# A change to a kernel

A Trainium2 kernel in raw Bass. Each change is traced through the code before it is run; then its result is given, and at the end why.

## The inputs

From the reference program:

~~~python
kernel_name = 'mk_early_fusion_d4_tok_img1024_r4_90a0c4'
~~~

The reference program's inputs, by name, type and shape:

~~~text
x: float32 [8, 256, 256, 1]
txt: float32 [8, 77, 256]
L0_tok_Wa: float32 [1024, 1]
L0_tok_ba: float32 [1]
L0_tok_Wd1: float32 [3072, 3]
L0_tok_bd1: float32 [3]
L0_tok_Wd2: float32 [12288, 3]
L0_tok_bd2: float32 [3]
L0_tok_Wd3: float32 [49152, 3]
L0_tok_bd3: float32 [3]
L0_attn_ln_g: float32 [256]
L0_attn_ln_b: float32 [256]
L0_attn_Wq: float32 [256, 256]
L0_attn_bq: float32 [256]
L0_attn_Wk: float32 [256, 256]
L0_attn_bk: float32 [256]
L0_attn_Wv: float32 [256, 256]
L0_attn_bv: float32 [256]
L0_ffn_wf: float32 [256, 256]
L0_ffn_uf: float32 [256, 256]
L0_ffn_bf: float32 [256]
L0_ffn_wi: float32 [256, 256]
L0_ffn_ui: float32 [256, 256]
L0_ffn_bi: float32 [256]
L0_ffn_wc: float32 [256, 256]
L0_ffn_uc: float32 [256, 256]
L0_ffn_bc: float32 [256]
L0_ffn_wo: float32 [256, 256]
L0_ffn_uo: float32 [256, 256]
L0_ffn_bo: float32 [256]
L0_ffn_in_c: float32 [256]
L1_attn_w_qkva: float32 [768, 256]
L1_attn_gamma: float32 [256]
L1_ffn_qweights: int32 [6, 256, 256]
L1_ffn_scales: float32 [6, 256, 16]
L1_ffn_biases: float32 [6, 256]
L1_ffn_lora_a: float32 [6, 32, 256]
L1_ffn_lora_b: float32 [6, 256, 32]
L1_ffn_ln_gamma: float32 [3, 256]
L1_ffn_ln_beta: float32 [3, 256]
L2_attn_Wq: float32 [256, 256]
L2_attn_bq: float32 [256]
L2_attn_Wk: float32 [256, 256]
L2_attn_bk: float32 [256]
L2_attn_Wv: float32 [256, 256]
L2_attn_bv: float32 [256]
L2_ffn_Wr: float32 [256, 8]
L2_ffn_br: float32 [8]
L2_ffn_W1: float32 [8, 256, 1024]
L2_ffn_W2: float32 [8, 1024, 256]
L3_attn_Wq: float32 [128, 1024]
L3_attn_Wk: float32 [128, 256]
L3_attn_Wv: float32 [128, 256]
L3_attn_Wo: float32 [1024, 256]
L3_attn_q_phase_angle: float32 [16]
L3_attn_alibi_log_slopes: float32 [16]
L3_ffn_W_sw: float32 [256, 8]
L3_ffn_b_sw: float32 [8]
L3_ffn_W1: float32 [8, 256, 1024]
L3_ffn_b1: float32 [8, 1024]
L3_ffn_W2: float32 [8, 1024, 256]
L3_ffn_b2: float32 [8, 256]
~~~

## The kernel

This version passes the check below. Parts that the changes do not touch are left out, as marked.

~~~python
from contextlib import ExitStack
import concourse.bass as bass
from concourse import mybir
F32 = mybir.dt.float32
F32R = mybir.dt.float32r
BF16 = mybir.dt.bfloat16
I32 = mybir.dt.int32
U32 = mybir.dt.uint32
ALU = mybir.AluOpType
ACT = mybir.ActivationFunctionType
AX = mybir.AxisListType
B = 8
T = 333
TT = 111
NT = 3
NTILES = B * NT
D = 256
# ... lines 18 to 21 left out
E = 8
# ... lines 23 to 32 left out
        sb = lambda name, shape, dt=F32: ctx.enter_context(nc.sbuf_tensor(name, shape, dt))
# ... lines 34 to 43 left out
        sb = lambda name, shape: ctx.enter_context(self.nc.sbuf_tensor(name, shape, F32))
        self.cols = sb("cols", [128, len(CNAMES), KT])
        self.rows = sb("rows", [TT, len(RNAMES), D])
# ... lines 47 to 75 left out
        sb = lambda name, shape, dt=F32: ctx.enter_context(nc.sbuf_tensor(name, shape, dt))
# ... lines 77 to 94 left out
        ps = ctx.enter_context(nc.psum_tensor("ps_gate", [128, 512], F32))
# ... lines 96 to 98 left out
        dots_done, summed, z_ready, exp_done, image_ready, group_ready = (
            sem(n) for n in ("dots_done", "summed", "z_ready", "exp_done", "image_ready", "group_ready"))
# ... lines 101 to 261 left out
def attention16(nc, sh, fills):
    H, DH = 16, 16
    NPAIR = 8
    NS = NPAIR * NT
    TE = T + 1
    HIGH = -4096
    AHEAD = 9
    with ExitStack() as ctx:
        sb = lambda name, shape, dt=F32: ctx.enter_context(nc.sbuf_tensor(name, shape, dt))
        pb = lambda name: ctx.enter_context(nc.psum_tensor(name, [128, 512], F32))
        pb2 = lambda name: ctx.enter_context(nc.psum_tensor(name, [128, 2, 512], F32))
# ... lines 273 to 288 left out
        PT = [sb(f"PT{i}", [TT, 2, NT, T]) for i in range(2)]
# ... lines 290 to 295 left out
        psS = [pb2(f"psS{i}") for i in range(2)]
        psT = pb2("psT")
        psO, psM = pb("psO"), pb("psM")
# ... lines 299 to 305 left out
        qt = lambda a: slice(a * TT, (a + 1) * TT)
        START = [("x", 0), ("x", 1), ("qk", 0), ("qk", 1), ("qk", 2), ("qk", 3), ("v", 0), ("v", 1), ("most", 0)]
        N0 = len(START)
        AT = [(1, "x", 0), (2, "x", 1), (3, "qk", 0), (4, "qk", 1), (5, "most", 1), (6, "ot", 3), (7, "qk", 2),
              (8, "qk", 3), (9, "ot", 0), (11, "most", 2), (12, "v", 0), (13, "v", 1), (15, "ot", 1), (17, "most", 3),
              (21, "ot", 2), (23, "most", 0)]
        before = lambda kind, j: (kind, j) == ("ot", 3)
# ... lines 313 to 318 left out
        def pieces(b, p, step, first, last):
            of = lambda kind, j: (b - 1, 1 - p) if before(kind, j) else (b, p) if own(kind, j) else (b + 1, 1 - p)
            return [(kind, j, *of(kind, j), begin(b) + n) for n, (at, kind, j) in enumerate(listed(first, last))
                    if at == step]
# ... lines 323 to 334 left out
        def some(n):
            return not isinstance(n, int) or n > 0
        def of(b, p, s):
            return (b, p, s) if s < NS else (b + 1, 1 - p, s - NS)
# ... lines 339 to 493 left out
            def piece(kind, j, b, p, n):
                if kind == "x":
                    act.wait_ge(piece_done, n + 1)
                    s_.activation(xT[:, j, :], psM[:, 0:T], ACT.Identity, bias=sh.col("a_b", j),
                                  scale=sh.col("a_g", j)).then_inc(piece_out, 1)
                if kind == "qk":
                    act.wait_ge(piece_done, n + 1)
                    if some(4 * b + j - 1):
                        act.wait_ge(low_ready, 4 * b + j - 1)
                    bias, scale = (bq4[:, j // 2:j // 2 + 1], DH ** -0.5) if j % 2 == 0 else (sh.col("a_bk", j // 2), 1.0)
                    s_.activation(raw[j % 2][:, :], psM[:, 0:T], ACT.Identity, bias=bias,
                                  scale=scale).then_inc(piece_out, 1)
# ... lines 506 to 511 left out
            def out(b, g):
                act.wait_ge(pv_done, NPAIR * b + 2 * g + 2)
                s_.activation(oS[:, :], psO[:, 0:T], ACT.Copy).then_inc(o_out, 1)
# ... lines 515 to 560 left out
            def scores(b, p, s):
                jp, t = s // NT, s % NT
                if t == 0 and jp % 4 == 0:
                    for n in (jp // 2, jp // 2 + 1):
                        pe.wait_ge(stack_in[n], 128 * (b + 1))
                if some(NS * b + s - 1):
                    pe.wait_ge(max_done, NS * b + s - 1)
                for half in range(2):
                    ph = slice(64 * half, 64 * half + 64)
                    r = mm(psS[s % 2][0:TT, half, 0:TE], qs[p][ph, jp, qt(t)], ks[p][ph, jp, :], start=True, stop=True)
                r.then_inc(s_done, 1)
# ... lines 572 to 584 left out
            def values(b, p, s):
                jp, a = s // NT, s % NT
                pe.wait_ge(exp_done, NS * b + s + 1)
                if s % 6 == 0 and some(4 * b + jp // 2):
                    pe.wait_ge(o_out, 4 * b + jp // 2)
                for half in range(2):
                    h = 2 * jp + half
                    at = 32 * (h % 4)
                    r = mm(psO[at:at + 32, 0:T], vS[p][:, a, h, :], PT[jp % 2][:, half, a, :], start=a == 0,
                           stop=a == NT - 1)
                if a == NT - 1:
                    r.then_inc(pv_done, 1)
# ... lines 597 to 619 left out
def recurrence(nc, sh):
    with ExitStack() as ctx:
        sb = lambda name, shape, dt=F32: ctx.enter_context(nc.sbuf_tensor(name, shape, dt))
        pb = lambda name: ctx.enter_context(nc.psum_tensor(name, [128, 512], F32))
# ... lines 624 to 631 left out
        ps = [pb(f"r_ps{i}") for i in range(8)]
# ... lines 633 to 637 left out
        qt = lambda a: slice(a * TT, (a + 1) * TT)
        GATES = (("f_wf", "f_uf", "f_bf"), ("f_wi", "f_ui", "f_bi"), ("f_wc", "f_uc", "f_bc"))
# ... lines 640 to 713 left out
            def turn(b):
                pe.wait_ge(xn_ready, b + 1)
                pe.wait_ge(xT_ready, 2 * b)
                for k in range(KT):
                    for t in range(NT):
                        r = nc.tensor.transpose(ps[6 + k][:, qt(t)], xn[:, t, 128 * k:128 * k + 128],
                                                sh.ident[0:TT, 0:TT])
                    r.then_inc(t_done, 1)
# ... lines 722 to 773 left out
        sb = lambda name, shape, dt=F32: ctx.enter_context(nc.sbuf_tensor(name, shape, dt))
        pb = lambda name: ctx.enter_context(nc.psum_tensor(name, [128, 512], F32))
# ... lines 776 to 781 left out
        psA = [pb(f"s_psA{i}") for i in range(2)]
# ... lines 783 to 785 left out
        scaled, xn_ready, t_done, xT_ready, a_done, a_out, k_done, q_done, y_ready, back_done, h_added = (
            sem("s_" + n) for n in ("scaled", "xn_ready", "t_done", "xT_ready", "a_done", "a_out", "k_done",
                                    "q_done", "y_ready", "back_done", "h_added"))
        block = ctx.enter_context(nc.Block())
        qt = lambda a: slice(a * TT, (a + 1) * TT)
# ... lines 791 to 846 left out
            def turn(b, p):
                pe.wait_ge(xn_ready, b + 1)
                pe.wait_ge(h_added, b - 1 if not isinstance(b, int) or b > 0 else 0)
                for k in range(KT):
                    for t in range(NT):
                        r = nc.tensor.transpose(psT[k][:, qt(t)], xn[p][:, t, 128 * k:128 * k + 128],
                                                sh.ident[0:TT, 0:TT])
                    r.then_inc(t_done, 1)
# ... lines 855 to 883 left out
        sb = lambda name, shape, dt=F32: ctx.enter_context(nc.sbuf_tensor(name, shape, dt))
# ... lines 885 to 897 left out
def quantised(nc, sh, pre):
    with ExitStack() as ctx:
        sb = lambda name, shape, dt=F32: ctx.enter_context(nc.sbuf_tensor(name, shape, dt))
        pb = lambda name: ctx.enter_context(nc.psum_tensor(name, [128, 512], F32))
# ... lines 902 to 912 left out
        scaled, lora_done, w_ready, x_ready, t_done, xT_ready, y_done, y_out, stats_ready, y_scaled, g_ready, begun, copied = (
# ... lines 914 to 916 left out
        qt = lambda a: slice(a * TT, (a + 1) * TT)
# ... lines 918 to 944 left out
        def _(dve):
# ... lines 946 to 961 left out
            for n in range(PASSES):
# ... lines 963 to 973 left out
                def body(b, p, has_next, n=n, first=first, norm=norm):
                    if not first and (not isinstance(b, int) or b < B - 2):
                        dve.wait_ge(t_done, B * n + b + 1)
# ... lines 977 to 996 left out
        def _(act):
            s = nc.scalar
            for n in range(PASSES):
                def turn_out(b, p, n=n):
                    act.wait_ge(t_done, B * n + b + 1)
                    for k in range(KT):
# ... lines 1003 to 1005 left out
                        else:
                            r = s.activation(xT[p][:, k, :], src, ACT.Gelu, bias=sh.col(f"q_b{n // 2}", k),
                                             scale=sh.col(f"q_g{n // 2}", k))
# ... lines 1009 to 1011 left out
        def _(pe):
            mm = nc.tensor.matmul
# ... lines 1014 to 1022 left out
            for n in range(PASSES):
                def turn(b, p, n=n):
                    pe.wait_ge(copied if n % 2 == 0 else x_ready, B * (n // 2) + b + 1)
                    pe.wait_ge(xT_ready, B * n + b - 1 if n > 0 or not isinstance(b, int) or b > 0 else 0)
                    for k in range(KT):
                        for t in range(NT):
                            r = nc.tensor.transpose(psT[p][k][:, qt(t)], xn[p][:, t, 128 * k:128 * k + 128],
                                                    sh.ident[0:TT, 0:TT])
                    r.then_inc(t_done, 1)
# ... lines 1032 to 1043 left out
def masked_attention(nc, sh, ins, experts):
    NP = 9
    LOWEST = -3.4028234663852886e38
    with ExitStack() as ctx:
        sb = lambda name, shape, dt=F32: ctx.enter_context(nc.sbuf_tensor(name, shape, dt))
        pb = lambda name: ctx.enter_context(nc.psum_tensor(name, [128, 512], F32))
# ... lines 1050 to 1052 left out
        qT = [sb(f"m_qT{i}", [128, KT, T]) for i in range(2)]
        kT = [sb(f"m_kT{i}", [128, KT, T]) for i in range(2)]
        vS = [sb(f"m_vS{i}", [TT, NT, D]) for i in range(2)]
        mask = sb("m_mask", [TT, 5 * TT])
        Sm = [sb(f"m_S{i}", [TT, T]) for i in range(2)]
        P = [sb(f"m_P{i}", [TT, T]) for i in range(2)]
        PT = [sb(f"m_PT{i}", [TT, NT, TT]) for i in range(2)]
        mx, nm, su, rec = (sb("m_" + n, [TT, 2]) for n in ("mx", "nm", "su", "rec"))
        bq = sb("m_bq", [128, KT])
        ps_tmp = sb("m_tmp", [TT, 2, NTILES])
        psM = [pb(f"m_psM{i}") for i in range(2)]
        psV = pb("m_psV")
        psS = [pb(f"m_psS{i}") for i in range(2)]
        psP = [pb(f"m_psP{i}") for i in range(2)]
        psO = pb("m_psO")
        (scaled, consts, xn_ready, piece_done, piece_out, v_done, v_out, s_done, max_done, exp_done, t_done, pt_done,
         pv_done, h_added, row_begun) = (sem("m_" + n) for n in (
# ... lines 1070 to 1072 left out
        qt = lambda a: slice(a * TT, (a + 1) * TT)
# ... lines 1074 to 1084 left out
        def _(dve):
# ... lines 1086 to 1100 left out
            def body(b, p, has_next):
                def row_max(u):
                    i = (p + u) % 2
                    dve.wait_ge(s_done, NT * b + u + 1)
                    dve.wait_ge(exp_done, NT * b + (u - 1 if u >= 1 else 0))
                    dve.sem_inc(row_begun, 1)
                    at = (2 - u) * TT
# ... lines 1108 to 1110 left out
                    v.tensor_scalar(nm[:, i:i + 1], mx[:, i:i + 1], -1.0, None, ALU.mult).then_inc(max_done, 1)
                def turned(u):
                    i = (p + u) % 2
                    dve.wait_ge(t_done, NT * b + u + 1)
                    dve.wait_ge(pv_done, NT * b + (u - 1 if u >= 1 else 0))
                    v.tensor_copy(PT[i][:, :, :], psP[i][0:TT, 0:T].rearrange("k (a q) -> k a q", a=NT)).then_inc(pt_done, 1)
                def combine(u):
# ... lines 1118 to 1120 left out
                    dve.wait_ge(pv_done, NT * b + u + 1)
                    hh = sh.h[:, 3 * b + u, :]
                    v.scalar_tensor_tensor(hh, psO[0:TT, 0:D], rec[:, i:i + 1], hh, ALU.mult, ALU.add).then_inc(h_added, 1)
                row_max(0)
                if has_next:
                    dve.wait_ge(piece_done, 6 * b + 2)
# ... lines 1127 to 1144 left out
        def _(act):
            s = nc.scalar
            act.wait_ge(consts, 2)
            def piece(b, p, k):
                act.wait_ge(piece_done, 6 * b + k + 1)
                src = psM[k % 2][:, 0:T]
                j = k % 2
                if k < 2:
                    r = s.activation(xT[:, j, :], src, ACT.Copy)
                elif k < 4:
                    r = s.activation(qT[p][:, j, :], src, ACT.Identity, bias=bq[:, j:j + 1], scale=1.0 / D)
                else:
                    r = s.activation(kT[p][:, j, :], src, ACT.Identity, bias=sh.col("m_bk", j))
                r.then_inc(piece_out, 1)
            for k in range(6):
                piece(0, 0, k)
            def body(b, p, has_next):
                def exp(u):
                    i = (p + u) % 2
                    act.wait_ge(max_done, NT * b + u + 1)
                    act.wait_ge(t_done, NT * b + (u - 1 if u >= 1 else 0))
                    act.wait_ge(h_added, NT * b + (u - 1 if u >= 1 else 0))
                    s.activation(P[i][:, :], Sm[i][:, :], ACT.Exp, bias=nm[:, i:i + 1],
                                 accum_out=su[:, i:i + 1]).then_inc(exp_done, 1)
# ... lines 1169 to 1182 left out
        def _(pe):
            mm = nc.tensor.matmul
            def piece(b, p, k):
                if k == 0:
                    pe.wait_ge(xn_ready, b + 1)
                if k in (0, 1):
                    pe.wait_ge(piece_out, 6 * b)
                else:
                    pe.wait_ge(piece_out, 6 * b + max(2, k - 1))
                j = k % 2
                if k < 2:
                    for t in range(NT):
                        r = nc.tensor.transpose(psM[j][:, qt(t)], xn[:, t, 128 * j:128 * j + 128],
                                                sh.ident[0:TT, 0:TT])
                else:
                    for c in range(KT):
                        r = mm(psM[j][:, 0:T], sh.wt("m_q" if k < 4 else "m_k", c, 128 * j, 128 * j + 128),
                               xT[:, c, :], start=c == 0, stop=c == KT - 1)
                r.then_inc(piece_done, 1)
# ... lines 1202 to 1210 left out
            def body(b, p, has_next):
                def scores(u):
                    i = (p + u) % 2
                    pe.wait_ge(max_done, NT * b + (u - 1 if u >= 1 else 0))
                    for c in range(KT):
                        r = mm(psS[i][0:TT, 0:T], qT[p][:, c, qt(u)], kT[p][:, c, :], start=c == 0, stop=c == KT - 1)
                    r.then_inc(s_done, 1)
                def turn(u):
                    i = (p + u) % 2
                    pe.wait_ge(exp_done, NT * b + u + 1)
                    pe.wait_ge(pt_done, NT * b + (u - 1 if u >= 1 else 0))
                    for a in range(NT):
                        r = nc.tensor.transpose(psP[i][0:TT, qt(a)], P[i][:, qt(a)], sh.ident[0:TT, 0:TT])
                    r.then_inc(t_done, 1)
                def product(u):
                    i = (p + u) % 2
                    pe.wait_ge(pt_done, NT * b + u + 1)
# ... lines 1228 to 1230 left out
                    r.then_inc(pv_done, 1)
# ... lines 1232 to 1258 left out
class Experts:
    SIZE = KT * 1024 + 8 * D
    def __init__(self, nc, ctx):
        end = 212863 // 32 * 32
        self.at = end - 4 * E * self.SIZE
# ... lines 1264 to 1268 left out
def router(nc, sh, ins, pre, wname, bname, capacity, o):
    NX = NTILES * E
    with ExitStack() as ctx:
        sb = lambda name, shape, dt=F32: ctx.enter_context(nc.sbuf_tensor(pre + name, shape, dt))
        pb = lambda name: ctx.enter_context(nc.psum_tensor(pre + name, [128, 512], F32))
# ... lines 1274 to 1296 left out
        NS = o["tiles"] if not capacity else 1
# ... lines 1298 to 1303 left out
        scaled, wr_in, consts, xn_ready, copied, t_done, xT_ready, l_done, l_out, oh_ready, counted, m_ready, p_ready = (
            sem(n) for n in ("scaled", "wr_in", "consts", "xn_ready", "copied", "t_done", "xT_ready", "l_done", "l_out",
                             "oh_ready", "counted", "m_ready", "p_ready"))
        block = ctx.enter_context(nc.Block())
        qt = lambda a: slice(a * TT, (a + 1) * TT)
# ... lines 1309 to 1335 left out
        def _(dve):
            v = nc.vector
            dve.wait_ge(scaled, 1)
            def norm(b, p):
                ago = b - 1 if not isinstance(b, int) or b > 0 else 0
                dve.wait_ge(copied, ago)
                dve.wait_ge(t_done, ago)
# ... lines 1343 to 1381 left out
            if not capacity:
# ... lines 1383 to 1409 left out
                v.tensor_copy(o["slot"][:, :], sl[:, :])
                dve.wait_ge(p_ready, 1)
# ... lines 1412 to 1435 left out
                v.tensor_copy(o["slot"][:, :], sl[:, :])
        @block.scalar
        def _(act):
            s = nc.scalar
            def body(b, p, has_next):
                act.wait_ge(t_done, b + 1)
# ... lines 1442 to 1445 left out
            if not capacity:
                act.wait_ge(m_ready, 1)
                s.activation(o["prob"][:, :], m[:, :], ACT.Exp, scale=-1.0).then_inc(p_ready, 1)
        @block.tensor
        def _(pe):
            mm = nc.tensor.matmul
            def turn(b, p):
                pe.wait_ge(xn_ready, b + 1)
                pe.wait_ge(xT_ready, b - 1 if not isinstance(b, int) or b > 0 else 0)
                for k in range(KT):
                    for t in range(NT):
                        r = nc.tensor.transpose(psT[p][k][:, qt(t)], xn[p][:, t, 128 * k:128 * k + 128],
                                                sh.ident[0:TT, 0:TT])
                r.then_inc(t_done, 1)
# ... lines 1460 to 1475 left out
            mm(psR[0:TT, 0:NX], tri[:, :], ohf, start=True, stop=True).then_inc(counted, 1)
MOE_TILES = (B * T + E * 127) // 128
def top1_experts(nc, sh, ins, experts, xs, ys):
    FF = 1024
    with ExitStack() as ctx:
        o = {"tiles": MOE_TILES}
        o["slot"] = ctx.enter_context(nc.sbuf_tensor("t_slot", [TT, NTILES], U32))
# ... lines 1483 to 1489 left out
        with ExitStack() as c2:
            sb = lambda name, shape, dt=F32: c2.enter_context(nc.sbuf_tensor("t_" + name, shape, dt))
            pb = lambda name: c2.enter_context(nc.psum_tensor("t_" + name, [128, 512], F32))
# ... lines 1493 to 1525 left out
            def _(act):
                sc = nc.scalar
                def body(s, p, i, nx, nx2):
# ... lines 1529 to 1534 left out
                    sc.activation(yb[p][:, :], psY[:, 0:D], ACT.Copy).then_inc(y_out, 1)
# ... lines 1536 to 1558 left out
            def _(pe):
                mm = nc.tensor.matmul
                def expert(s):
                    return nc.tensor.value_load(o["tile_expert"][0:1, bass.ds(s, 1)], min_val=0, max_val=E - 1)
                def turn(s, p, i):
                    pe.wait_ge(x_in[p], 16 * (i + 1))
                    pe.wait_ge(xT_ready, s)
                    for k in range(KT):
                        r = nc.tensor.transpose(psT[:, 128 * k:128 * k + 128], xb[p][:, 128 * k:128 * k + 128], sh.ident[:, :])
                    r.then_inc(x_turned, 1)
# ... lines 1569 to 1582 left out
                def body(s, p, i, nx, nx2):
# ... lines 1584 to 1595 left out
                    for c in range(8):
                        if c % 4 == 0:
                            pe.wait_ge(gT_ready, 2 * s + c // 4 + 1)
                        at = KT * FF + D * c
# ... lines 1600 to 1603 left out
def scatter_tokens(nc, o, xs, pre, meanwhile):
    with nc.semaphore(pre + "scattered") as scattered, nc.Block() as block:
        @block.gpsimd
        def _(pool):
            for t in range(NTILES):
                nc.gpsimd.indirect_dma_start(out=xs[:, :], out_offset=bass.IndirectOffsetOnAxis(o["slot"][:, t:t + 1], 0),
# ... lines 1610 to 1614 left out
def combine_experts(nc, sh, ctx, o, ys, pre, out):
    with ExitStack() as c2:
        y = c2.enter_context(nc.sbuf_tensor(pre + "y", [TT, NTILES, D], F32))
        st = c2.enter_context(nc.sbuf_tensor(pre + "st", [TT, 6], F32))
        fetched = [c2.enter_context(nc.semaphore(f"{pre}fetched{b}")) for b in range(B)]
        added = c2.enter_context(nc.semaphore(pre + "added"))
        sent = c2.enter_context(nc.semaphore(pre + "sent"))
        block = c2.enter_context(nc.Block())
        rows = o["slot"] if out is None else o["back"]
        @block.gpsimd
        def _(pool):
            for t in range(NTILES):
                nc.gpsimd.indirect_dma_start(out=y[:, t, :], out_offset=None, in_=ys[:, :],
                                             in_offset=bass.IndirectOffsetOnAxis(rows[:, t:t + 1], 0)).then_inc(fetched[t // NT], 16)
# ... lines 1629 to 1654 left out
                    sync.dma_start(out[b].rearrange("(t p) c -> p t c", p=TT),
                                   sh.h[:, NT * b:NT * b + NT, :]).then_inc(sent, 16)
                sync.wait_ge(sent, 16 * B)
H3, KVH, DH3 = 16, 4, 64
# ... lines 1659 to 1667 stand in the diff
    with ExitStack() as ctx:
        sb = lambda name, shape, dt=F32: ctx.enter_context(nc.sbuf_tensor("l_" + name, shape, dt))
        pb = lambda name: ctx.enter_context(nc.psum_tensor("l_" + name, [128, 512], F32))
        sem = lambda name: ctx.enter_context(nc.semaphore("l_" + name))
# ... lines 1672 to 1676 left out
        wo = sb("wo", [128, NC, D])
# ... lines 1678 to 1682 left out
        future = sb("future", [TT, T])
        am = sb("am", [TT, H3, T])
        xn = sb("xn", [TT, NT, D])
        xT = sb("xT", [128, KT, T])
# ... lines 1687 to 1702 stand in the diff
         scale_begun) = (sem(n) for n in (
             "w_in", "scaled", "rel_ready", "ang_ready", "sin_ready", "slope_ready", "consts", "xn_ready", "piece_done",
             "piece_out", "s_done", "min_done", "exp_done", "rec_done", "p_ready", "p_last_ready", "t_done", "pt_done",
             "pv_done", "o_out", "row_begun", "scale_begun"))
        block = ctx.enter_context(nc.Block())
# ... lines 1708 to 1721 stand in the diff
        def tail(t):
            return "out", t, B - 1, 1, 18 * (B - 1) + 12 + 3 + t
        def batches(eng, body):
            body(0, 0, True, False)
            with eng.Fori(0, (B - 2) // 2) as i:
                body(2 * i + 1, 1, False, False)
                body(2 * i + 2, 0, False, False)
# ... lines 1729 to 1736 stand in the diff
                sync.dma_start(ang[:, half, :], ins["l_ang"].partition_broadcast(128)).then_inc(w_in, 16)
            sync.dma_start(slope[:, :], ins["l_slope"].partition_broadcast(TT)).then_inc(w_in, 16)
            sync.dma_start(wq_in[:, :, :, :], ins["l_wq"].rearrange("p (h d r) -> p h d r", h=H3, r=2)).then_inc(w_in, 16)
            sync.dma_start(wk[:, :], ins["l_wk"]).then_inc(w_in, 16)
            sync.dma_start(wv[:, :], ins["l_wv"]).then_inc(w_in, 16)
            sync.dma_start(wo[:, :, :], ins["l_wo"]).then_inc(w_in, 16)
            stream.prefetch(sync)
        @block.gpsimd
        def _(pool):
# ... lines 1746 to 1750 left out
            g.affine_select(out=future[:, :], in_=future[:, :], compare_op=ALU.is_ge, fill=BIG, base=2 * TT,
                            pattern=[[-1, T]], channel_multiplier=1).then_inc(rel_ready, 1)
            def body(b, p, has_next):
                for c in range(NC):
                    pool.wait_ge(rec_done, NC * b + c + 1)
# ... lines 1756 to 1764 stand in the diff
            v = nc.vector
            dve.wait_ge(scaled, 1)
            def norm(b):
                for t in range(NT):
# ... lines 1769 to 1804 left out
            for h in range(H3):
                v.scalar_tensor_tensor(am[:, h, :], rel[:, :], slope[:, h:h + 1], future[:, :], ALU.mult, ALU.add)
            def piece(kind, j, b, p, n):
                if kind == "v":
                    dve.wait_ge(piece_done, n + 1)
                    v.tensor_copy(vS[p][:, j, :], psM[0:TT, 0:D]).then_inc(piece_out, 1)
                if kind == "out":
                    dve.wait_ge(piece_done, n + 1)
                    hh = sh.h[:, 3 * b + j, :]
                    v.tensor_tensor(hh, hh, psM[0:TT, 0:D], ALU.add).then_inc(piece_out, 1)
# ... lines 1815 to 1863 stand in the diff
                        piece(*tail(t))
            batches(dve, body)
        @block.scalar
        def _(act):
            s_ = nc.scalar
            act.wait_ge(ang_ready, 1)
            s_.activation(cs[:, :, :], ang[:, :, :], ACT.Sin).then_inc(sin_ready, 1)
            s_.activation(slope[:, :], slope[:, :], ACT.Exp).then_inc(slope_ready, 1)
            def piece(kind, j, b, p, n):
                if kind == "x":
                    act.wait_ge(piece_done, n + 1)
                    s_.activation(xT[:, j, :], psM[:, 0:T], ACT.Copy).then_inc(piece_out, 1)
                if kind == "q":
                    act.wait_ge(piece_done, n + 1)
                    s_.activation(qT[p][:, j, :], psM[:, 0:T], ACT.Copy).then_inc(piece_out, 1)
# ... lines 1879 to 1926 stand in the diff
            mm = nc.tensor.matmul
            def piece(kind, j, b, p, n):
                if kind == "x" and j == 0:
                    pe.wait_ge(xn_ready, b + 1)
                if kind == "out" and j == 0:
                    pe.wait_ge(o_out, NC * b + NC)
                if some(n):
                    pe.wait_ge(piece_out, n)
                if kind == "x":
                    for t in range(NT):
                        r = nc.tensor.transpose(psM[:, qt(t)], xn[:, t, 128 * j:128 * j + 128], sh.ident[0:TT, 0:TT])
                if kind == "q":
                    r = mm(psM[:, 0:T], wq[:, 2 * j:2 * j + 2, :, :].rearrange("p h d r -> p (h d r)"), xT[:, 1, :],
                           start=True, stop=True)
                if kind == "k":
                    r = mm(psM[:, 0:T], wk[:, 128 * j:128 * j + 128], xT[:, 1, :], start=True, stop=True)
                if kind == "v":
# ... lines 1944 to 1975 stand in the diff
                    for half in range(2):
                        kv = 2 * (c // 4) + half
                        r = mm(psO[64 * half:64 * half + 64, TT * a:T], vS[p][:, a, DH3 * kv:DH3 * kv + DH3],
                               PT[c % 2][:, half, a, TT * a:T], start=a == 0, stop=a == NT - 1, skip_group_check=True)
                r.then_inc(pv_done, 1)
            for n, (kind, j) in enumerate(START):
                if n == 2:
# ... lines 1983 to 2001 stand in the diff
                        piece(*tail(t))
            batches(pe, body)
CAP = B * T // E
GELU_IN = 1.4142135623730951 / 1.41421
GELU_OUT = 1.41421 / 1.4142135623730951
class Stream:
# ... lines 2008 to 2011 left out
    def load(self, eng, e, p, layer):
        part = slice(0, KT * 1024) if layer == 0 else slice(KT * 1024, Experts.SIZE)
        eng.dma_start(self.w[p][:, part], self.src[bass.ds(e, 1), :, part].rearrange("e p n -> (e p) n")
# ... lines 2015 to 2019 left out
def capacity_experts(nc, sh, ins, stream, xs, ys, out):
    assert CAP == T
    with ExitStack() as ctx:
        o = {}
        o["xall"] = ctx.enter_context(nc.sbuf_tensor("c_xall", [TT, NTILES, D], F32))
        for n, dt in (("slot", U32), ("back", U32), ("keep", F32), ("drop", F32)):
# ... lines 2026 to 2028 left out
        with ExitStack() as c2:
            sb = lambda name, shape, dt=F32: c2.enter_context(nc.sbuf_tensor("c_" + name, shape, dt))
            pb = lambda name: c2.enter_context(nc.psum_tensor("c_" + name, [128, 512], F32))
            sem = lambda name: c2.enter_context(nc.semaphore("c_" + name))
# ... lines 2033 to 2038 left out
            b2 = sb("b2", [TT, E, D])
            psT = [pb(f"psT{i}") for i in range(2)]
            psH = [pb(f"psH{i}") for i in range(4)]
            psY = [pb(f"psY{i}") for i in range(2)]
# ... lines 2043 to 2047 left out
            block = c2.enter_context(nc.Block())
            qt = lambda a: slice(a * TT, (a + 1) * TT)
# ... lines 2050 to 2072 left out
            def _(pool):
                pool.dma_start(b1[:, :, :], ins["c_b1"]).then_inc(b_in, 16)
                pool.dma_start(b2[:, :, :], ins["c_b2"].partition_broadcast(TT)).then_inc(b_in, 16)
# ... lines 2076 to 2102 left out
            def _(act):
                s = nc.scalar
                act.wait_ge(b1_ready, 1)
                def body(e, p, i, has_next):
                    for f in range(NF):
                        act.wait_ge(h_done, NF * e + f + 1)
                        s.activation(hT[p][:, f, :], psH[f % 4][:, 0:T], ACT.Gelu, bias=b1[:, e, f:f + 1],
                                     scale=GELU_IN).then_inc(g_ready, 1)
                experts2(act, body)
            @block.tensor
            def _(pe):
                mm = nc.tensor.matmul
                def turn(e, p, i):
                    pe.wait_ge(x_in[p], 16 * (i + 1))
                    pe.wait_ge(xT_ready, e)
                    for k in range(KT):
                        for t in range(NT):
                            r = nc.tensor.transpose(psT[k][:, qt(t)], xb[p][:, t, 128 * k:128 * k + 128],
                                                    sh.ident[0:TT, 0:TT])
                    r.then_inc(x_turned, 1)
# ... lines 2123 to 2133 left out
                def body(e, p, i, has_next):
# ... lines 2135 to 2139 left out
                    for t in range(NT):
                        pe.wait_ge(y_out, NT * e + (t - 1 if t >= 2 else 0))
                        for f in range(NF):
                            at = KT * 1024 + D * f
# ... lines 2144 to 2229 left out
def kernel(**inputs):
# ... lines 2231 to 2234 left out
    arrays, args = {}, {}
    for name, a in layout(inputs).items():
        arrays[f"in_{name}_dram"] = a
        args[name] = nc.dram_tensor(f"in_{name}_dram", a.shape, _mybir.dt.from_np(a.dtype), kind="ExternalInput").ap()
# ... lines 2239 to 2242 left out
~~~

## The check

Each version is built for the chip and then run in the instruction-level simulator with its race detector on. The run must end, and the outputs must be finite and agree with the reference within bounds. A version can fail by a data race, a semaphore race, a deadlock, NaN or inf, wrong values, a read of memory that it has not written, or a refusal by the build. The simulator fills memory that was never written with NaN and refuses most reads of bytes that still belong to an earlier tile. The race detector takes semaphore waits and drains, with what follows from them, as order. Queue order serves between TensorE's matmuls and transposes, except in the row-tile case below; on another engine it does not order a compute instruction's write after an earlier compute instruction's read, whatever the distance. It also counts as data races, when nothing orders them, two engines on one PSUM bank and 32-partition quadrant, reads included; two matmuls from different row tiles of one tiling mode into one bank and quadrant; and two Pool instructions in which different Q7 cores both read or both write the same 16 partitions, the cores being counted from each operand's start partition. A wait on an engine's compute instruction covers its earlier compute instructions. Most reads of SBUF or PSUM bytes last written under another tensor's name are refused, padding included.

## Change 1, to the kernel above

~~~diff
--- before.py
+++ after.py
@@ -1659,9 +1659,7 @@
 HEAD_ORDER = [(2 * (c // 4) + half) * (H3 // KVH) + c % 4 for c in range(8) for half in range(2)]
 def alibi_attention(nc, sh, ins, stream):
     NC = 8
-    NS = NC * NT
-    AHEAD = 5
-    NB = 12
+    NU = 2 * NT
     N0 = 15
     BIG = 3.4028234663852886e38
     PI = 3.141592653589793
@@ -1687,16 +1685,15 @@
         qT = [sb(f"qT{i}", [128, NC, T]) for i in range(2)]
         kT = [sb(f"kT{i}", [128, 2, T]) for i in range(2)]
         vS = [sb(f"vS{i}", [TT, NT, D]) for i in range(2)]
-        Sm = [sb(f"S{i}", [TT, T]) for i in range(4)]
-        P = [sb(f"P{i}", [TT, T]) for i in range(NB)]
+        Sm = sb("S", [TT, 2, 2 * T])
+        P = [sb(f"P{i}", [TT, 2, 2 * T]) for i in range(4)]
         PT = [sb(f"PT{i}", [TT, 2, NT, T]) for i in range(2)]
-        oT = sb("oT", [128, NC, T])
-        nm = sb("nm", [TT, NB])
-        su = sb("su", [TT, NB])
-        ri = sb("ri", [TT, NB])
+        oT = [sb(f"oT{i}", [128, NC, T]) for i in range(2)]
+        nm = sb("nm", [TT, 2, NU])
+        su = sb("su", [TT, 2, NU])
+        ri = sb("ri", [TT, 2, NU])
         ps_tmp = sb("tmp", [TT, 2, NTILES])
-        psS = [[pb(f"psS{i}{half}") for half in range(2)] for i in range(2)]
-        psP = ctx.enter_context(nc.psum_tensor("l_psP", [128, 2, 512], F32))
+        psA, psB, psP = (ctx.enter_context(nc.psum_tensor(f"l_{n}", [128, 2, 512], F32)) for n in ("psA", "psB", "psP"))
         psO, psM = pb("psO"), pb("psM")
         (w_in, scaled, rel_ready, ang_ready, sin_ready, slope_ready, consts, xn_ready, piece_done, piece_out, s_done,
          min_done, exp_done, rec_done, p_ready, p_last_ready, t_done, pt_done, pv_done, o_out, row_begun,
@@ -1708,14 +1705,16 @@
         qt = lambda a: slice(a * TT, (a + 1) * TT)
         START = [("x", 0), ("x", 1), ("k", 0), ("k", 1)] + [("q", c) for c in range(NC)] + [("v", t) for t in range(NT)]
         assert len(START) == N0
-        AT = [(2, "x", 0), (3, "out", 0), (4, "out", 1), (5, "out", 2), (6, "x", 1), (7, "k", 0), (8, "k", 1)]
-        AT += [(9 + c, "q", c) for c in range(NC)] + [(17 + t, "v", t) for t in range(NT)]
-        def pieces(b, p, step, first, last):
+        AT = [(0, "x", 0), (1, "x", 1), (2, "k", 0), (3, "k", 1), (4, "q", 0), (5, "q", 1), (7, "out", 0),
+              (10, "out", 1), (13, "out", 2), (15, "q", 2), (16, "q", 3), (17, "v", 0), (18, "q", 4), (19, "q", 5),
+              (20, "v", 1), (21, "q", 6), (22, "q", 7), (23, "v", 2)]
+        at = lambda t: TT * (t * (t + 1) // 2)
+        def pieces(b, p, c, slot, first, last):
             n = N0 if first else 18 * b + 12
-            for at, kind, j in AT:
+            for place, kind, j in AT:
                 if first and kind == "out" or last and kind != "out":
                     continue
-                if at == step:
+                if place == 3 * c + slot:
                     return [(kind, j, *((b - 1, 1 - p) if kind == "out" else (b + 1, 1 - p)), n)]
                 n += 1
             return []
@@ -1729,8 +1728,8 @@
             body(B - 1, 1, False, True)
         def some(n):
             return not isinstance(n, int) or n > 0
-        def of(b, p, s):
-            return (b, p, s) if s < NS else (b + 1, 1 - p, s - NS)
+        def of(b, p, c):
+            return (b, p, c) if c < NC else (b + 1, 1 - p, c - NC)
         @block.sync
         def _(sync):
             for half in range(2):
@@ -1756,9 +1755,9 @@
                     pool.sem_inc(scale_begun, 1)
                     for t in range(2):
                         for half in range(2):
-                            i, n = (6 * c + 2 * t + half) % NB, TT * (t + 1)
-                            r = g.tensor_scalar(P[i][:, 0:n], P[i][:, 0:n], ri[:, i:i + 1], None, ALU.mult)
-                        r.then_inc(p_ready, 1)
+                            Pt = P[c % 4][:, half, at(t):at(t + 1)]
+                            r = g.tensor_scalar(Pt, Pt, ri[:, c % 2, 2 * t + half:2 * t + half + 1], None, ALU.mult)
+                    r.then_inc(p_ready, 1)
             both(pool, body)
         @block.vector
         def _(dve):
@@ -1815,49 +1814,62 @@
                     if j == NT - 1:
                         dve.drain()
                         batch_stats(nc, dve, sh, b)
-            def rows(b, s):
-                c, t = s // NT, s % NT
+            def rows(b, c, t):
                 n = TT * (t + 1)
                 for half in range(2):
-                    u = 2 * s + half
-                    dve.wait_ge(s_done, 2 * NS * b + u + 1)
-                    if some(2 * NS * b + u - 3):
-                        dve.wait_ge(exp_done, 2 * NS * b + u - 3)
+                    i = 2 * t + half
+                    dve.wait_ge(s_done, NU * (NC * b + c) + (i + 1 if t == 2 else 4))
+                    if some(NC * b + c):
+                        dve.wait_ge(exp_done, NU * (NC * b + c - 1) + i + 1)
                     dve.sem_inc(row_begun, 1)
-                    v.tensor_tensor_reduce(Sm[u % 4][:, 0:n], psS[s % 2][half][0:TT, 0:n], am[:, 2 * c + half, T - n:T],
-                                           1.0, BIG, ALU.add, ALU.min, nm[:, u % NB:u % NB + 1]).then_inc(min_done, 1)
+                    ps = psB[0:TT, half, 0:T] if t == 2 else psA[0:TT, half, at(t):at(t + 1)]
+                    v.tensor_tensor_reduce(Sm[:, half, at(t):at(t + 1)], ps, am[:, 2 * c + half, T - n:T],
+                                           1.0, BIG, ALU.add, ALU.min, nm[:, c % 2, i:i + 1]).then_inc(min_done, 1)
             def reciprocals(b, c):
-                dve.wait_ge(exp_done, 2 * NS * b + 6 * c + 6)
-                a = 6 * (c % 2)
-                v.tensor_scalar(ri[:, a:a + 6], su[:, a:a + 6], 1.0, None, ALU.add)
-                dve.drain()
-                v.reciprocal(ri[:, a:a + 6], ri[:, a:a + 6]).then_inc(rec_done, 1)
-            def turned(b, s):
-                c, t = s // NT, s % NT
-                dve.wait_ge(t_done, NS * b + s + 1)
-                if t == 0 and some(NC * b + c - 1):
-                    dve.wait_ge(pv_done, NC * b + c - 1)
-                for half in range(2):
-                    r = v.tensor_copy(PT[c % 2][:, half, 0:t + 1, qt(t)],
-                                      psP[0:TT, half, 0:TT * (t + 1)].rearrange("k (a q) -> k a q", a=t + 1))
+                dve.wait_ge(exp_done, NU * (NC * b + c + 1))
+                v.tensor_scalar(ri[:, c % 2, :], su[:, c % 2, :], 1.0, None, ALU.add)
+                dve.drain()
+                v.reciprocal(ri[:, c % 2, :], ri[:, c % 2, :]).then_inc(rec_done, 1)
+            def turned(b, c, part):
+                u = NC * b + c
+                dve.wait_ge(t_done, 2 * u + part + 1)
+                if part == 0:
+                    if some(u - 1):
+                        dve.wait_ge(pv_done, u - 1)
+                    v.tensor_copy(PT[c % 2][:, :, 0, 0:2 * TT], psP[0:TT, :, 0:2 * TT])
+                    r = v.tensor_copy(PT[c % 2][:, :, 1, qt(1)], psP[0:TT, :, 2 * TT:T])
+                else:
+                    r = v.tensor_copy(PT[c % 2][:, :, :, qt(2)],
+                                      psP[0:TT, :, 0:T].rearrange("k h (a q) -> k h a q", a=NT))
                 r.then_inc(pt_done, 1)
-            def row_step(b, p, r, last):
-                if r < NS or not last:
-                    rows(*of(b, p, r)[::2])
-                c = r // NT - 1
-                if r % NT == 0 and c >= 0 and (c < NC or not last):
-                    reciprocals(*((b, c) if c < NC else (b + 1, c - NC)))
             for n, (kind, j) in enumerate(START):
                 piece(kind, j, 0, 0, n)
-            for r in range(AHEAD):
-                row_step(0, 0, r, False)
+            for t in range(NT):
+                rows(0, 0, t)
+            reciprocals(0, 0)
+            for t in range(NT):
+                rows(0, 1, t)
             def body(b, p, first, last):
-                for s in range(NS):
-                    if s == 0 and not last:
+                for c in range(NC):
+                    if c == 0 and not last:
                         norm(b + 1)
-                    row_step(b, p, s + AHEAD, last)
-                    turned(b, s)
-                    for args in pieces(b, p, s, first, last):
+                    if c + 1 < NC or not last:
+                        reciprocals(*of(b, p, c + 1)[::2])
+                    b2, _, c2 = of(b, p, c + 2)
+                    new = c + 2 < NC or not last
+                    if new:
+                        rows(b2, c2, 0)
+                    for args in pieces(b, p, c, 0, first, last):
+                        piece(*args)
+                    if new:
+                        rows(b2, c2, 1)
+                    turned(b, c, 0)
+                    for args in pieces(b, p, c, 1, first, last):
+                        piece(*args)
+                    if new:
+                        rows(b2, c2, 2)
+                    turned(b, c, 1)
+                    for args in pieces(b, p, c, 2, first, last):
                         piece(*args)
                 if last:
                     for t in range(NT):
@@ -1879,48 +1891,57 @@
                 if kind == "k":
                     act.wait_ge(piece_done, n + 1)
                     s_.activation(kT[p][:, j, :], psM[:, 0:T], ACT.Copy).then_inc(piece_out, 1)
-            def exps(b, s):
-                n = TT * (s % NT + 1)
-                if some(NS * b + s - 5):
-                    act.wait_ge(t_done, NS * b + s - 5)
+            def exps(b, c, t):
+                u = NC * b + c
+                if t == 0 and some(u - 3):
+                    act.wait_ge(t_done, 2 * (u - 3))
                 for half in range(2):
-                    u = 2 * s + half
-                    i = u % NB
-                    act.wait_ge(min_done, 2 * NS * b + u + 1)
-                    s_.activation(P[i][:, 0:n], Sm[u % 4][:, 0:n], ACT.Exp, bias=nm[:, i:i + 1], scale=-1.0,
-                                  accum_out=su[:, i:i + 1]).then_inc(exp_done, 1)
+                    i = 2 * t + half
+                    act.wait_ge(min_done, NU * u + i + 1)
+                    s_.activation(P[c % 4][:, half, at(t):at(t + 1)], Sm[:, half, at(t):at(t + 1)], ACT.Exp,
+                                  bias=nm[:, c % 2, i:i + 1], scale=-1.0,
+                                  accum_out=su[:, c % 2, i:i + 1]).then_inc(exp_done, 1)
             def scale_last(b, c):
                 act.wait_ge(rec_done, NC * b + c + 1)
                 for half in range(2):
-                    i = (6 * c + 4 + half) % NB
-                    r = s_.activation(P[i][:, :], P[i][:, :], ACT.Copy, scale=ri[:, i:i + 1])
+                    Pt = P[c % 4][:, half, at(2):at(3)]
+                    r = s_.activation(Pt, Pt, ACT.Copy, scale=ri[:, c % 2, 4 + half:5 + half])
                 r.then_inc(p_last_ready, 1)
-            def out(b, c, last=False):
+            def out(b, p, c):
                 act.wait_ge(pv_done, NC * b + c + 1)
-                if c == 0 and some(b):
-                    act.wait_ge(piece_done, 18 * b + (15 if last else 16))
-                s_.activation(oT[:, c, :], psO[:, 0:T], ACT.Copy).then_inc(o_out, 1)
-            def exp_step(b, p, r, last):
-                if r < NS or not last:
-                    exps(*of(b, p, r)[::2])
-                c = (r - 1) // NT - 1
-                if (r - 1) % NT == 0 and c >= 0 and (c < NC or not last):
-                    scale_last(*((b, c) if c < NC else (b + 1, c - NC)))
+                s_.activation(oT[p][:, c, :], psO[:, 0:T], ACT.Copy).then_inc(o_out, 1)
             for n, (kind, j) in enumerate(START):
                 piece(kind, j, 0, 0, n)
-            for r in range(AHEAD):
-                exp_step(0, 0, r, False)
+            for t in range(NT):
+                exps(0, 0, t)
+            scale_last(0, 0)
+            for t in range(NT):
+                exps(0, 1, t)
             def body(b, p, first, last):
-                for s in range(NS):
-                    exp_step(b, p, s + AHEAD, last)
-                    if s == 2 and not first:
-                        out(b - 1, NC - 1)
-                    if s % NT == 2 and s >= 5:
-                        out(b, s // NT - 1, last)
-                    for args in pieces(b, p, s, first, last):
+                for c in range(NC):
+                    if c + 1 < NC or not last:
+                        scale_last(*of(b, p, c + 1)[::2])
+                    b2, _, c2 = of(b, p, c + 2)
+                    new = c + 2 < NC or not last
+                    if new:
+                        exps(b2, c2, 0)
+                    for args in pieces(b, p, c, 0, first, last):
+                        piece(*args)
+                    if c >= 2:
+                        out(b, p, c - 2)
+                    elif not first:
+                        out(b - 1, 1 - p, NC + c - 2)
+                    if new:
+                        exps(b2, c2, 1)
+                    for args in pieces(b, p, c, 1, first, last):
+                        piece(*args)
+                    if new:
+                        exps(b2, c2, 2)
+                    for args in pieces(b, p, c, 2, first, last):
                         piece(*args)
                 if last:
-                    out(b, NC - 1)
+                    out(b, p, NC - 2)
+                    out(b, p, NC - 1)
             batches(act, body)
         @block.tensor
         def _(pe):
@@ -1944,32 +1965,38 @@
                     r = mm(psM[0:TT, 0:D], xT[:, 0, qt(j)], wv[:, :], start=True, stop=True)
                 if kind == "out":
                     for c in range(NC):
-                        r = mm(psM[0:TT, 0:D], oT[:, c, qt(j)], wo[:, c, :], start=c == 0, stop=c == NC - 1)
+                        r = mm(psM[0:TT, 0:D], oT[p][:, c, qt(j)], wo[:, c, :], start=c == 0, stop=c == NC - 1)
                 r.then_inc(piece_done, 1)
-            def scores(b, p, s):
-                c, t = s // NT, s % NT
-                n = TT * (t + 1)
-                if some(2 * NS * b + 2 * s - 2):
-                    pe.wait_ge(min_done, 2 * NS * b + 2 * s - 2)
+            def scores(b, p, c):
+                u = NC * b + c
+                for t in range(NT):
+                    n = TT * (t + 1)
+                    if t == 0 and some(u):
+                        pe.wait_ge(min_done, NU * u - 2)
+                    if t == 2 and some(u):
+                        pe.wait_ge(min_done, NU * u)
+                    for half in range(2):
+                        ph = slice(64 * half, 64 * half + 64)
+                        ps = psB[0:TT, half, 0:T] if t == 2 else psA[0:TT, half, at(t):at(t + 1)]
+                        mm(ps, qT[p][ph, c, qt(t)], kT[p][ph, c // 4, 0:n],
+                           start=True, stop=True, skip_group_check=True).then_inc(s_done, 1)
+            def turn(b, c, part):
+                u = NC * b + c
+                if part == 0:
+                    pe.wait_ge(p_ready, u + 1)
+                else:
+                    pe.wait_ge(p_last_ready, u + 1)
+                if some(2 * u + part):
+                    pe.wait_ge(pt_done, 2 * u + part)
+                blocks = [(0, 0), (1, 0), (1, 1)] if part == 0 else [(2, 0), (2, 1), (2, 2)]
                 for half in range(2):
-                    ph = slice(64 * half, 64 * half + 64)
-                    mm(psS[s % 2][half][0:TT, 0:n], qT[p][ph, c, qt(t)], kT[p][ph, c // 4, 0:n],
-                       start=True, stop=True).then_inc(s_done, 1)
-            def turn(b, s):
-                c, t = s // NT, s % NT
-                if t < 2:
-                    pe.wait_ge(p_ready, 2 * (NC * b + c) + t + 1)
-                else:
-                    pe.wait_ge(p_last_ready, NC * b + c + 1)
-                if some(NS * b + s):
-                    pe.wait_ge(pt_done, NS * b + s)
-                for half in range(2):
-                    for a in range(t + 1):
-                        r = nc.tensor.transpose(psP[0:TT, half, qt(a)], P[(2 * s + half) % NB][:, qt(a)],
+                    for i, (t, a) in enumerate(blocks):
+                        r = nc.tensor.transpose(psP[0:TT, half, qt(i)],
+                                                P[c % 4][:, half, at(t) + TT * a:at(t) + TT * a + TT],
                                                 sh.ident[0:TT, 0:TT])
                 r.then_inc(t_done, 1)
             def values(b, p, c):
-                pe.wait_ge(pt_done, NS * b + NT * c + NT)
+                pe.wait_ge(pt_done, 2 * (NC * b + c) + 2)
                 if some(NC * b + c):
                     pe.wait_ge(o_out, NC * b + c)
                 for a in range(NT):
@@ -1983,19 +2010,24 @@
                     pe.wait_ge(consts, 1)
                 piece(kind, j, 0, 0, n)
             pe.wait_ge(piece_out, N0)
-            for s in range(AHEAD):
-                scores(0, 0, s)
+            scores(0, 0, 0)
+            scores(0, 0, 1)
             def body(b, p, first, last):
-                for s in range(NS):
-                    if s + AHEAD < NS or not last:
-                        scores(*of(b, p, s + AHEAD))
-                    turn(b, s)
-                    if s == 1 and not first:
+                for c in range(NC):
+                    if c + 2 < NC or not last:
+                        scores(*of(b, p, c + 2))
+                    for args in pieces(b, p, c, 0, first, last):
+                        piece(*args)
+                    turn(b, c, 0)
+                    for args in pieces(b, p, c, 1, first, last):
+                        piece(*args)
+                    turn(b, c, 1)
+                    for args in pieces(b, p, c, 2, first, last):
+                        piece(*args)
+                    if c > 0:
+                        values(b, p, c - 1)
+                    elif not first:
                         values(b - 1, 1 - p, NC - 1)
-                    if s % NT == 1 and s >= 4:
-                        values(b, p, s // NT - 1)
-                    for args in pieces(b, p, s, first, last):
-                        piece(*args)
                 if last:
                     values(b, p, NC - 1)
                     for t in range(NT):
~~~

### Trace

1. Hunks in order.
 - Constants: NS, AHEAD and NB go, and `NU = 6` comes in.
 - Buffers: one `Sm` [TT,2,666], four `P` [TT,2,666], two `oT`, and `nm/su/ri` as [TT,2,6]. psA, psB and psP take two banks each, with psO and psM.
 - Schedule: `AT` is keyed by `3*c + slot`; `at(t)` gives 0, 111, 333, 666.
 - `of` works on pairs c.
 - Pool: one `p_ready` per pair.
 - DVE: new `rows`, `reciprocals`, `turned` and body.
 - ACT: new `exps`, `scale_last`, `out` and body.
 - PE: new `out` operand, `scores`, `turn`, `values` wait, prologue and body.

2. PSUM space: 2+2+2+1+1 = 8 banks, the whole of PSUM. psA uses columns up to 333 of 512 in each half and psB uses 333, so each matmul stays in one bank.

3. SBUF space. P goes from 15984 to 21312 bytes, oT from 10656 to 21312, and Sm stays at 5328, so growth is about 15984 bytes. The printed tensors of this layer (am 21312, qT 21312, P 21312, oT 21312, PT 15984, wo 8192 and others) come to roughly 140 KiB. `sh.h` at 24 KiB and the expert stream come on top. The allocations of `sh`, the stream and several tensors are left out, so the total cannot be formed. This layer uses no `sh.col`, `sh.row` or `sh.wt` in its printed lines. Space stays a residual risk.

4. Piece numbers. AT has 18 entries, sorted by place. The first body starts at n=15, skips three outs and ends at 30 = 18*1+12. The last starts at 18*7+12 = 138, its outs take 138 to 140, and `tail` begins at 18*7+15 = 141. All three engines use the same places.

5. Are psA and psB free when PE writes? Let u = 8b+c. `min_done >= 6u-2` means rows i=0..3 of u-1 are done, which are the psA readers. `min_done >= 6u` before t=2 covers psB. For u=1 the values are 4 and 6. DVE reads psA only after `s_done` 6u+4, when PE has left both its banks. At t=2 it waits for 6u+5 for half 0 while PE may write half 1, which is another bank. The halves are different row tiles, but half 0 always goes to bank 0 and half 1 to bank 1. No collision here.

6. Start flags in psA: t=1 clears the bits of t=0's bank, but each product is one matmul and the Trainium skill states that only bits are cleared, not data. t=0's values survive.

7. Single `Sm`: rows of u overwrite u-1's piece after `exp_done >= 6(u-1)+i+1`, exactly the exp that read it. The same wait covers `nm[:, c%2, i]`, whose last reader was the exp of u-2.

8. Four P buffers: `exps` at t=0 waits `t_done >= 2(u-3)`, which is both parts of u-4. At u=4 that is 2, so pair 0 is fully transposed. NC=8 keeps c%4 and c%2 consistent across batches.

9. `su` and `ri`, two slots. ACT rewrites su for u after `scale_last(u-2)`, which waited rec_done u-1, so DVE has read it. Is `ri` overwritten while Pool still reads it? `reciprocals(c+1)` follows `turned(c-1, 0)` and `turned(c-1, 1)` on DVE. Their t_done waits follow PE's `p_ready` and `p_last_ready` waits for c-1, so both readers of that slot are done. The drain between the two ri instructions is kept.

10. Pool: four in-place instructions on disjoint columns, all from partition 0, with the increment on the last. The wait on rec_done implies all six exps of the pair, so unscaled P is complete. ACT's in-place scale of at(2):at(3) waits on the same count and touches other bytes.

11. Transposes: blocks (0,0),(1,0),(1,1) read P at 0, 111, 222; part 1 reads 333, 444, 555. `turned` puts the first two in PT a=0, q 0:222, the third in a=1, qt(1), and part 1 in a=0..2, qt(2). `values` reads a=0 over 0:333, a=1 over 111:333 and a=2 over 222:333, all written. psP is reused after pt_done 2u+part. PT is reused after pv_done u-1, which is pair u-2. The DVE patterns have at most three free dimensions and one PSUM input.

12. `oT[p]`: batch b writes it from c=2 of body b. The readers of batch b-2 are out pieces at places 7, 10 and 13 of body b-1, and ACT later waited piece_done of q2 at place 15 there. The removed `piece_done` wait is therefore replaced. PE's out waits o_out 8b, met when ACT does pair 7 at c=1; out 0 stands at c=2. `out` takes p = 1-p from `pieces`, matching `out(b-1, 1-p, ...)`.

13. Do scores see qT and kT? scores(b+1,0) is issued at c=6, scores(b+1,1) at c=7. k0, k1, q0, q1 are at places 2 to 5, and the piece at 7 waits for all their evacuations. q2 to q7 are covered by later pieces up to v2 at place 23, which waits for q7. v2 itself, in a last body without x pieces, is covered because `values` waits a pt_done that DVE gives after its v2 copy. Buffer reuse of qT, kT, vS and xT follows PE queue order, through piece_done.

14. Does anything wait in a ring? Prologue: scores(0,1) needs min_done 4, then 6, from rows(0,0,·), which need only s_done. reciprocals(0,0) needs exp_done 6, then ACT scale_last, then rows(0,1,·) with exp_done 1 to 6. Middle c=3: PE scores(5) needs rows(4), of the previous trip; turn(3,·) needs reciprocals(3) of the previous trip; values(2) needs out(1), which ACT does after exps(5,0), fed by this trip's scores. The slot-1 piece here, out 1, waits for the evacuation of out 0, of the previous trip; in a trip that has a slot-0 piece, the slot-1 piece waits for the slot-0 evacuation, which follows exps(c+2,0). Where a trip has a slot-2 piece, it waits for the slot-1 evacuation, which follows exps(c+2,1), fed by rows(c+2,1). Nothing needs a later PE instruction. Tail: values(7) waits o_out 63, from out(6), which needs values(6) at c=7. No ring closes.

15. Names: `at` in `pieces` is renamed to `place`, so the lambda is not hidden. Dynamic counts stay positive, since integer batch 0 goes through `some`.

16. Weighing: no ordering fault was found. The riskiest new access is the two-slot `ri` rewrite against Pool, closed by `dve.wait_ge(t_done, 2 * u + part + 1)`. The remaining doubt is the SBUF total, which cannot be formed. The forecast is a pass.

Verdict before the run: it passes the check (chance of passing: 79 in 100).

### Result

The version passed the check. It also gave the right result on a Trainium2 chip.

## Why change 1 passed

A near version failed with a data race:

~~~text
PsumBankConflict: PSUM bank conflict (core 0): DVE READ(l_psA) and the earlier PE WRITE(l_psA) both use PSUM bank 0, partitions 0-31, and nothing orders them: the earlier instruction is PE instruction #4081 and engine DVE is only synchronized with PE instructions through #4079.
Prior Instruction I-13305 :  PE Matmult out=[dt.float32@l_psA_set+111:[[1024, 111], [1, 222]]] in=[dt.float32@l_kT0_set:[[666, 64], [1, 222]], dt.float32@l_qT0_set+111:[[2664, 64], [1, 111]]] start_tensor_calc=True stop_tensor_calc=True tile_size=(64, 128) tile_position=(0, 0)  update:S[l_s_done]++1
[cut]
~~~

From that version to this one:

~~~diff
--- before.py
+++ after.py
@@ -1819,5 +1819,5 @@
                 for half in range(2):
                     i = 2 * t + half
-                    dve.wait_ge(s_done, NU * (NC * b + c) + i + 1)
+                    dve.wait_ge(s_done, NU * (NC * b + c) + (i + 1 if t == 2 else 4))
                     if some(NC * b + c):
                         dve.wait_ge(exp_done, NU * (NC * b + c - 1) + i + 1)
~~~

The place that could most easily have broken is psA. The change packs the scores of t=0 and t=1 into the same bank of each half: `psA[0:TT, half, at(t):at(t + 1)]`. PE writes in the order t=0 half 0, t=0 half 1, t=1 half 0, t=1 half 1, each with its own `s_done` increment. Columns 0 to 110 and 111 to 332 of bank 0 are disjoint, but the rule goes by bank and 32-partition quadrant, reads included. The PSUM page of the Trainium skill and the message both state it.

The passing line is `dve.wait_ge(s_done, NU * (NC * b + c) + (i + 1 if t == 2 else 4))`. DVE touches psA only when all four matmuls are done. In the other direction, `pe.wait_ge(min_done, NU * u - 2)` keeps PE off psA until the four rows of the previous pair are read. At t=2, counts 5 and 6 are enough, as each psB bank takes one matmul per pair.

The near version waited `i + 1`, which is 1 for t=0 half 0. Its message shows PE #4081 writing `l_psA_set+111` at `tile_position=(0, 0)`, the t=1 half 0 matmul, with DVE ordered only through #4079, likely the t=0 half 0 matmul. The message does not print the DVE instruction; it is likely the t=0 half 0 row. The near version on a chip: not run.

The trace in hindsight. Step 5 decided it: DVE reads psA "only after `s_done` 6u+4", the line that the near version lacks. Step 16 ranked the `ri` rewrite as riskiest, but the near run points to psA.

Step 3 is false in "roughly 140 KiB": the printed allocations of the layer sum to 133,628 bytes, about 130.5 KiB.

Step 13 is false for the first body in "the piece at 7 waits for all their evacuations": `out` is skipped there, and the next piece is q2 at place 15, still ahead of place 18, where scores(b+1,0) are issued.

The SBUF total rested on left-out lines; the pass settles that it fits. The chip run gave the right result as well.

To carry over. When a change packs several matmul outputs into one PSUM bank, check that the reader's wait covers the last matmul into that bank and quadrant, not only the one whose columns it reads, and that the next writer waits for the last reader of that bank.
